# A change to a kernel

A Trainium2 kernel in raw Bass. Each change is traced through the code before it is run; then its result is given, and at the end why.

## The inputs

From the reference program:

~~~python
kernel_name = 'mk_seq_postln_d1_jaxref_r8_65ff3b'
~~~

The reference program's inputs, by name, type and shape:

~~~text
L0_attn_hidden_states: float32 [2, 1024, 128]
L0_attn_Wq: float32 [128, 128]
L0_attn_bq: float32 [128]
L0_attn_Wk: float32 [128, 128]
L0_attn_bk: float32 [128]
L0_attn_Wv: float32 [128, 128]
L0_attn_bv: float32 [128]
L0_ffn_ln1_g: float32 [128]
L0_ffn_ln1_b: float32 [128]
L0_ffn_ln2_g: float32 [128]
L0_ffn_ln2_b: float32 [128]
L0_ffn_wq: float32 [128, 128]
L0_ffn_bq: float32 [128]
L0_ffn_wk: float32 [128, 128]
L0_ffn_bk: float32 [128]
L0_ffn_wv: float32 [128, 128]
L0_ffn_bv: float32 [128]
L0_ffn_wo: float32 [128, 128]
L0_ffn_bo: float32 [128]
L0_ffn_gate_w: float32 [128, 8]
L0_ffn_gate_b: float32 [8]
L0_ffn_w1: float32 [8, 128, 512]
L0_ffn_b1: float32 [8, 512]
L0_ffn_w2: float32 [8, 512, 128]
L0_ffn_b2: float32 [8, 128]
~~~

## The kernel

This version passes the check below. Parts that the changes do not touch are left out, as marked.

~~~python
from contextlib import ExitStack
import numpy as np
import concourse.bass as bass
from concourse import mybir
ALU = mybir.AluOpType
ACT = mybir.ActivationFunctionType
AX_X = mybir.AxisListType.X
F32 = mybir.dt.float32
I32 = mybir.dt.int32
BF16 = mybir.dt.bfloat16
P = 128
B, SEQ, HS = 2, 1024, 128
H, D = 16, 8
BLK = 64
TT = SEQ // P
G = B * TT
E, F = 8, 512
FC = F // P
PAIRS = H // 2
UNITS = B * PAIRS
# ... lines 21 to 27 left out
SCALE = float(np.float32(1.0 / np.sqrt(D)))
EPS = 1e-5
ROOT_STEPS = 3
NQ = 4
ROWS6 = 6 * D
ROWS9 = ROWS6 + 3
# ... lines 34 to 40 stand in the diff
    return BLK * {0: 0, SEQ // BLK - 1: 1, 1: SEQ // BLK - 1}.get(i, i)
def heads_of(u):
    p, odd = divmod(u % PAIRS, 2)
    return 4 * p + odd, 4 * p + 2 + odd
class Layer:
# ... lines 46 to 56 stand in the diff
    L.kinds = ["full"]
# ... lines 58 to 75 stand in the diff
    def single_v(h, e, j, col):
        o = j // 2 * P
        return [(h, j % 2, e, (col, BLK), "upp", block_col(2 * j - 1) // P, o),
                (h, j % 2, e, (col, BLK), "low", block_col(2 * j + 2) // P, o + BLK)]
    t1, t6 = block_col(2) // P, block_col(13) // P
    first = [dict(n=512, mms=[(ALL, i * P, (t * P, P), (0, 1, 0, P)) for i, t in enumerate(range(4 * s, 4 * s + 4))])
             for s in range(2)]
    odd = dict(n=512, mms=[(ALL, 0, (0, P), (P, 4, 2 * P, P))])
    even = dict(n=512, mms=[(ALL, 0, (0, P), (2 * P, 3, 2 * P, P)),
# ... lines 85 to 87 left out
                            (UPP, 448, (block_col(1), BLK), (t7 + BLK, 1, 0, BLK))])
    own = dict(n=512, mms=[(ALL, (j - 1) * P, (j * P, P), (j * P, 1, 0, P)) for j in range(1, 5)])
    rest = dict(n=512, mms=[(ALL, (j - 5) * P, (j * P, P), (j * P, 1, 0, P)) for j in (5, 6)] +
# ... lines 91 to 96 stand in the diff
        dict(last=1, mms=both(lambda h: [(h, 0, 0, (0, P), "full", 0, 0), (h, 1, 1, (0, 512), "full", 0, 0)] +
                              [(h, 0, 0, (t * P, P), "full", t, 0) for t in range(1, 4)])),
        dict(last=3, mms=both(lambda h: [(h, 0, 2, (0, P), "full", 4, 0), (h, 1, 3, (384, BLK), "low", TT - 1, 384),
# ... lines 100 to 103 left out
        dict(last=4, mms=both(lambda h: [(h, j % 2, 4, ((j - 1) * P, P), "full", j, j // 2 * P) for j in range(1, 5)])),
        dict(last=5, mms=both(lambda h: [(h, j % 2, 5, ((j - 5) * P, P), "full", j, j // 2 * P) for j in (5, 6)] +
                              [x for a, b_ in ((1, 2), (3, 4))
                               for pair in zip(single_v(h, 5, a, 2 * P + (a - 1) * BLK),
                                               single_v(h, 5, b_, 2 * P + (b_ - 1) * BLK)) for x in pair])),
        dict(last=6, mms=both(lambda h: [x for pair in zip(single_v(h, 6, 5, 0), single_v(h, 6, 6, BLK)) for x in pair]))]
    L.kinds = ["full", "low", "upp"]
    return L
def mark_ends(L):
    flat = [(g, i, m[:2]) for g, gr in enumerate(L.av_groups) for i, m in enumerate(gr["mms"])]
    first, final = {}, {}
    for g, i, key in flat:
        first.setdefault(key, (g, i))
        final[key] = (g, i)
    for g, gr in enumerate(L.av_groups):
        gr["mms"] = [m + (first[m[:2]] == (g, i), final[m[:2]] == (g, i)) for i, m in enumerate(gr["mms"])]
    return L
QKV_STEPS = [("XT", 0, 0), ("XT", 1, 2)] + \
# ... lines 122 to 128 left out
NORM_STEPS = [("RES", 0, 0)] + [("SUM", (0, i), 4 + i) for i in range(TT // 2)] + [("ROOT", 0, 8)] + \
    [("SCALE", (0, i), 13 + i) for i in range(TT // 2)] + [("SUM", (1, i), 17 + i) for i in range(TT // 2)] + \
    [("ROOT", 1, 21)] + [("SCALE", (1, i), 26 + i) for i in range(TT // 2)] + [("AFFINE", 0, 29), ("AFFINE", 1, 32)]
POST_STEPS = [("CT", 0, 0), ("CT", 1, 2), ("WO", 0, 4), ("WO", 1, 6)] + \
# ... lines 133 to 202 stand in the diff
        def pb(name, shape, dt=F32):
            return ctx.enter_context(nc.psum_tensor(name, shape, dt))
        def sem(name):
            return ctx.enter_context(nc.semaphore(name))
        X = sb("X", [P, G, HS])
        X1 = sb("X1", [P, G, HS])
        CTX = sb("CTX", [P, TT, B, H * D])
        XT = sb("XT", [P, G * P])
        HN2 = sb("HN2", [P, G, ROW])
        VST = sb("VST", [P, TT, B, H * D])
        QS = sb("QS", [P, B, NSLOT, 2, SEQ], BF16)
        QKT = sb("QKT", [P, NQ, 2, SEQ], BF16)
        TQ = [sb(f"TQ{i}", [P, 512]) for i in range(4)]
        WRAW = sb("WRAW", [P, 3, HS])
        WQKV = sb("WQKV", [P, 3 * HS])
        WF = sb("WF", [P, 3 * HS])
        BQK = sb("BQK", [P, 2, 2])
        BV = sb("BV", [P, 2, HS])
        WO = sb("WO", [P, HS])
# ... lines 222 to 224 left out
        B1R = sb("B1R", [E * FC, P])
        IDF = sb("IDF", [P, P])
# ... lines 227 to 233 stand in the diff
        OS = sb("OS", [P, 512])
        RS = sb("RS", [P, 32])
# ... lines 236 to 263 left out
        XSB = QKT[:].rearrange("p i w t -> p (i w t)").bitcast(F32)[:, 0:SLOTS * ROW].rearrange("p (s n) -> p s n", n=ROW)
# ... lines 265 to 267 left out
        HT = [work[:, o + i * F:o + (i + 1) * F] for i in range(ROUND)]
# ... lines 269 to 271 left out
        WC = [free[:, (E + i) * WEXP:(E + i + 1) * WEXP] for i in range(2)] + \
# ... lines 273 to 275 left out
        ID1 = [sb(f"ID1{i}", [P, 1], mybir.dt.uint32) for i in range(ROUND)]
        MOE = CTX[:].rearrange("p t b c -> p (t b) c")
# ... lines 278 to 299 stand in the diff
        s_res = sem("s_res"); s_newton = sem("s_newton"); s_aff = sem("s_aff")
        s_woe = sem("s_woe"); s_oh = sem("s_oh"); s_xt = sem("s_xt"); s_xte = sem("s_xte")
        s_count = sem("s_count"); s_pos = sem("s_pos"); s_zero = sem("s_zero"); s_zeroed = sem("s_zeroed")
        s_tri = sem("s_tri"); s_jc = sem("s_jc"); s_we = sem("s_we"); s_scat = sem("s_scat")
        s_xs = [sem(f"s_xs{i}") for i in range(SLOTS // 8)]
        s_wc = sem("s_wc"); s_h = sem("s_h"); s_hte = sem("s_hte"); s_ids = sem("s_ids")
        s_y = sem("s_y"); s_ye = sem("s_ye"); s_id = sem("s_id")
        s_back = [sem(f"s_back{i}") for i in range(ROUND)]; s_moe = [sem(f"s_moe{b}") for b in range(B)]
        s_fin = sem("s_fin"); s_fin1 = sem("s_fin1")
# ... lines 309 to 329 stand in the diff
            w, half = k
            return 2 * half + (1 - w)
        def part(b, w, slot, half):
            return QS[:, b, slot, w, half * 512:(half + 1) * 512]
# ... lines 334 to 336 left out
        def root_steps(eng, ops, s, count, v, y, t):
            for i in range(ROOT_STEPS):
                for j, ins in enumerate((lambda: ops.tensor_tensor(t, y, y, ALU.mult),
# ... lines 340 to 342 left out
                    ins().then_inc(s, 1)
                    eng.wait_ge(s, count + 4 * i + j + 1)
        block = ctx.enter_context(nc.Block())
        @block.sync
        def _(sp):
# ... lines 348 to 366 left out
            sp.dma_start(GB[:], gate_b.partition_broadcast(P)).then_inc(s_small, 16)
            for i, v in enumerate((ln1_g, ln1_b, ln2_g, ln2_b, fbo)):
                sp.dma_start(ROWS[:, i, :], v.partition_broadcast(P)).then_inc(s_small, 16)
            sp.dma_start(B1R[:], b1.rearrange("e (c f) -> (e c) f", f=P)).then_inc(s_small, 16)
            sp.wait_ge(s_zero, 1)
# ... lines 372 to 374 left out
            def do(kind, li, u, k):
                v = UNITS * li + u
                if kind == "LOAD":
                    b = u // PAIRS
                    if u % PAIRS == 0:
                        if (li, b) == (0, 0):
                            sp.wait_ge(s_first, 4 * 3)
                        else:
                            sp.wait_ge(s_split4, 6 * 4 * (2 * li + b))
# ... lines 384 to 390 stand in the diff
                                     ).then_inc(s_load[v % NQ], 16)
                if kind == "MT":
                    wait_out(sp, (kind, li, u, k))
                    for h in range(2):
                        row = 64 * h + ROWS6
                        sp.dma_start(QKT[row:row + 3, v % NQ, 0, :].rearrange("s (t q) -> s t q", t=TT),
                                     MT[v % 2][h * 3 * TT:(h + 1) * 3 * TT, :]).then_inc(s_mrow[v % 2], 16)
            for act_ in ACTS:
                do(*act_)
            for i in range(NQ):
                sp.wait_ge(s_load[i], 32 * (2 * UNITS // NQ))
            sp.dma_start(WA[:, :, 0:F], w1.rearrange("e h f -> h e f")).then_inc(s_we, 16)
# ... lines 403 to 405 left out
            sp.dma_start(WA[:, :, B2_AT:B1_AT], b2.rearrange("e n -> (e n)").partition_broadcast(P)
                         .rearrange("p (e n) -> p e n", n=HS)).then_inc(s_we, 16)
# ... lines 408 to 429 left out
        def _(pool):
# ... lines 431 to 459 left out
            def do(kind, li, u, k):
                v = UNITS * li + u
                if kind == "PJQ" and (li, u) == (0, 0):
                    w, half = k
# ... lines 464 to 467 left out
                if kind in ("P0", "P1", "P2", "P3", "P4"):
                    w, half = k
                    i = piece(li, u, k)
                    c = 6 * (4 * (2 * li + u - 1) + i)
                    hi, mid, lo = (Q_HI, Q_MID, Q_LO) if w == 0 else (K_HI, K_MID, K_LO)
# ... lines 473 to 513 left out
                if kind == "V":
                    L, b = LAYERS[li], u // PAIRS
                    if u % PAIRS == 0:
                        wait_out(pool, ("PJV", li, b, 1))
                    wait(pool, s_av, before(NAV, v - 1))
                    h0 = heads_of(u)[0]
                    src = VST[:, :, b, :].rearrange("p t (r d) -> p t r d", d=D)[:, :, h0:h0 + 3:2, :]
                    for i, kd in enumerate(L.kinds):
# ... lines 522 to 536 stand in the diff
                    pool.wait_ge(s_split, c + 2)
                    nc.gpsimd.tensor_copy(m[:, :, 1, :], r).then_inc(s_split, 1)
                    pool.wait_ge(s_split, c + 3)
                    nc.gpsimd.tensor_tensor(m[:, :, 2, :], r, m[:, :, 1, :], ALU.subtract).then_inc(s_split, 1)
# ... lines 541 to 563 left out
                    pool.indirect_dma_start(out=YS, out_offset=bass.IndirectOffsetOnAxis(ap=ID1[i][:], axis=0),
                                            in_=YT[i], in_offset=None).then_inc(s_back[i], 16)
# ... lines 566 to 573 stand in the diff
            scaled = [False]
            def do(kind, li, u, k):
                v = UNITS * li + u
                if kind == "EXP" and not scaled[0]:
                    act.wait_ge(s_small, 16 * 12)
                    nc.scalar.mul(WF[:, 0:HS], WF[:, 0:HS], SCALE).then_inc(s_wready, 1)
# ... lines 580 to 622 stand in the diff
            with act.Fori(0, SLOTS // ROUND) as r:
                for i in range(ROUND):
# ... lines 625 to 628 left out
                    nc.scalar.copy(WC[i].unsqueeze(1), WA[:, bass.ds(e, 1), :]).then_inc(s_wc, 1)
# ... lines 630 to 635 left out
        def _(dve):
            chain = [0]
            def link(ins):
                chain[0] += 1
                ins.then_inc(s_dve, 1)
                dve.wait_ge(s_dve, chain[0])
            def step(ins):
                chain[0] += 1
                ins.then_inc(s_dve, 1)
# ... lines 645 to 651 left out
            def do(kind, li, u, k):
                v = UNITS * li + u
                if kind == "PJQ" and (li, u) == (0, 0):
                    w, half = k
# ... lines 656 to 663 stand in the diff
                    nc.vector.tensor_tensor(part(u, w, lo[0], half), TQ[i][:], part(u, w, mid[0], half),
                                            ALU.subtract).then_inc(s_first, 1)
                    nc.vector.tensor_copy(part(u, w, mid[1], half), part(u, w, mid[0], half)).then_inc(s_first, 1)
                if kind == "PJV":
                    if li == 1:
# ... lines 669 to 676 stand in the diff
                    if li == 1 and k[0] == 0:
                        dve.wait_ge(s_res, u + 1)
# ... lines 679 to 681 left out
                    wait(dve, s_norm, TT * n if k[0] == 0 else TT * n - TT + 2 * k[1] + 2)
                    tiles = (2 * k[1], 2 * k[1] + 1)
# ... lines 684 to 706 left out
                if kind == "AFFINE" and (li, u) == (2, 1):
                    dve.wait_ge(s_norm, TT * (4 + u) + 4 * k + 4)
                    xb = HN2[:, TT + 4 * k:TT + 4 * k + 4, 0:HS]
                    link(nc.vector.tensor_tensor(xb, xb, ROWS[:, 2:3, :].broadcast_to([P, 4, HS]), ALU.mult))
# ... lines 711 to 752 stand in the diff
                                            cells[:, :, 0:D].rearrange("p (t r) d -> p t r d", r=4),
                                            RS[:].rearrange("p (t r) -> p t r", r=4).unsqueeze(3).broadcast_to([P, TT, 4, D]),
                                            ALU.mult).then_inc(s_dread, 1)
            for act_ in ACTS:
                do(*act_)
            wait_out(dve, ("GATE", 2, 1, 0))
# ... lines 759 to 830 left out
            for b in range(B):
                g0, g1 = b * TT, (b + 1) * TT
# ... lines 833 to 845 left out
                nc.vector.tensor_scalar(NMR[:, g0:g1], NMR[:, g0:g1], -1.0, None, ALU.mult).then_inc(s_stat, 1)
# ... lines 847 to 850 left out
        @block.tensor
        def _(pe):
# ... lines 853 to 865 stand in the diff
                if n == 1:
                    return line[:, c0:c0 + width]
                cells = line.rearrange("r (c q) -> r c q", q=width)
                i, by = c0 // width, apart // width
                return cells[:, i:i + by * (n - 1) + 1:by, :]
            def spread(ps, of):
                return ps if of[1] == 1 else ps.rearrange("p (c q) -> p c q", c=of[1])
            def do(kind, li, u, k):
                v = UNITS * li + u
                if kind == "XT":
                    if li == 0:
                        pe.wait_ge(s_x[u], 16 * 5)
                    else:
                        pe.wait_ge(s_src, 2 * u + k + 1)
# ... lines 880 to 886 stand in the diff
                    if (li, u) == (1, 0):
                        pe.wait_ge(s_wready, 3)
                        pe.wait_ge(s_small, 16 * 12)
# ... lines 890 to 957 stand in the diff
                    if k == 0:
# ... lines 959 to 965 stand in the diff
                                        PR[:, (before(NX, v) + e) % RING, h, c0:c0 + cn],
                                        start=first and v % 2 == 0, stop=final and v % 2 == 1,
                                        skip_group_check=True, tile_position=(0, r))
                    ins.then_inc(s_av, 1)
                if kind == "MT":
# ... lines 971 to 987 stand in the diff
            pe.wait_ge(s_tri, 3)
            oh = OH[:].rearrange("p g e -> p (g e)")
            pe.matmul(PO[:, 0:G * E], TRI[:], oh, start=True, stop=True).then_inc(s_count, 1)
            pe.matmul(RB[0][:, 0:G * E], ONES[:], oh, start=True, stop=True).then_inc(s_count, 1)
            pe.matmul(RB[0][:, 2 * P:2 * P + 1], TRI[:], ONES[:, 0:1], start=True, stop=True).then_inc(s_count, 1)
            for q in range(SLOTS // 4):
                pe.wait_ge(s_xs[q // 2], 16)
                wait(pe, s_xte, q - 1)
                for t in range(4):
                    ins = pe.transpose(XB[q % 2][:, t * P:(t + 1) * P], XSB[:, 4 * q + t, 0:HS], IDF[:])
                ins.then_inc(s_xt, 1)
# ... lines 999 to 1002 left out
            with pe.Fori(0, SLOTS // ROUND) as r:
                for step_, i in MOE_ORDER:
                    n = r * ROUND + i
                    if step_ == "w1":
                        pe.wait_ge(s_wc, n + 1)
                        pe.wait_ge(s_hte, (n + 1) * FC)
                        for f in range(FC):
                            ins = pe.matmul(TB[i][:, f * P:(f + 1) * P], WC[i][:, f * P:(f + 1) * P],
                                            XST[:, bass.ds(n * P, P)], start=True, stop=True)
                        ins.then_inc(s_h, 1)
                    else:
                        pe.wait_ge(s_hte, (n + ROUND + 1) * FC)
                        pe.wait_ge(s_ye, n + 1)
                        for f in range(FC):
                            ins = pe.matmul(YB[i], HT[i][:, f * P:(f + 1) * P],
# ... lines 1018 to 1024 left out
def kernel(**inputs):
# ... lines 1026 to 1031 left out
    for name in _NAMES:
        a = _np.ascontiguousarray(inputs[name])
        arrays[f"in_{name}_dram"] = a
        args.append(nc.dram_tensor(f"in_{name}_dram", a.shape, _mybir.dt.from_np(a.dtype), kind="ExternalInput").ap())
    args.append(nc.dram_tensor("out_0_dram", (B, SEQ, HS), F32, kind="ExternalOutput").ap())
# ... lines 1037 to 1039 left out
~~~

## The check

Each version is built for the chip and then run in the instruction-level simulator with its race detector on. The run must end, and the outputs must be finite and agree with the reference within bounds. A version can fail by a data race, a semaphore race, a deadlock, NaN or inf, wrong values, a read of memory that it has not written, or a refusal by the build. The simulator fills memory that was never written with NaN and refuses most reads of bytes that still belong to an earlier tile. The race detector takes semaphore waits and drains, with what follows from them, as order. Queue order serves between TensorE's matmuls and transposes, except in the row-tile case below; on another engine it does not order a compute instruction's write after an earlier compute instruction's read, whatever the distance. It also counts as data races, when nothing orders them, two engines on one PSUM bank and 32-partition quadrant, reads included; two matmuls from different row tiles of one tiling mode into one bank and quadrant; and two Pool instructions in which different Q7 cores both read or both write the same 16 partitions, the cores being counted from each operand's start partition. A wait on an engine's compute instruction covers its earlier compute instructions. Most reads of SBUF or PSUM bytes last written under another tensor's name are refused, padding included.

## Change 1, to the kernel above

~~~diff
--- before.py
+++ after.py
@@ -34,7 +34,7 @@
 NSLOT = 6
 Q_HI, Q_MID, Q_LO = (0, 1, 2), (3, 4), (5,)
 K_HI, K_MID, K_LO = (0, 3, 5), (1, 4), (2,)
-NR = 3
+NR, NE = 2, 3
 RING = 8
 ALL, LOW, UPP = (0, P), (0, BLK), (BLK, P)
 def block_col(i):
@@ -46,11 +46,11 @@
     pass
 def full_layer():
     L = Layer()
-    L.max_steps = [dict(n=512, col=(k, t), mms=[(ALL, 0, (t * P, P), (k * 512, 1, 0, 512))])
-                   for t in range(TT) for k in range(2)]
-    L.halves = TT
+    L.max_acts = [dict(tiles=(t,), n=1024, mms=[(ALL, k * 512, (t * P, P), (k * 512, 1, 0, 512)) for k in range(2)])
+                  for t in range(TT)]
     L.exp_steps = [dict(n=512, mms=[(ALL, 0, (kt * P, P), (a * P, 4, 2 * P, P))])
                    for kt in range(TT) for a in range(2)]
+    L.exp_acts = [(2 * kt, 2 * kt + 1) for kt in range(TT)]
     L.av_groups = [dict(last=2 * kt + 1,
                         mms=[(h, a, 2 * kt + a, (0, 512), "full", kt, 0) for a in range(2) for h in range(2)])
                    for kt in range(TT)]
@@ -58,18 +58,17 @@
     return L
 def block_layer():
     L = Layer()
-    L.max_steps = [dict(n=512, col=(k, 0), mms=[(ALL, 0, (0, P), (k * 512, 1, 0, 512))]) for k in range(2)]
-    for j in range(1, TT - 1):
-        L.max_steps.append(dict(n=320, col=(0, j), mms=[
-            (ALL, 0, (j * P, P), (0, 2, j * P, P)),
-            (LOW, 2 * P, (j * P, BLK), (block_col(2 * j - 1), 1, 0, BLK)),
-            (UPP, 2 * P, (j * P + BLK, BLK), (block_col(2 * j + 2), 1, 0, BLK))]))
     t7 = (TT - 1) * P
-    L.max_steps.append(dict(n=256, col=(0, TT - 1), mms=[
+    L.max_acts = [dict(tiles=(0,), n=1024, mms=[(ALL, k * 512, (0, P), (k * 512, 1, 0, 512)) for k in range(2)])]
+    for j in range(1, TT - 1, 2):
+        L.max_acts.append(dict(tiles=(j, j + 1), n=320, mms=[m for i in (0, 1) for m in [
+            (ALL, 512 * i, ((j + i) * P, P), (0, 2, (j + i) * P, P)),
+            (LOW, 512 * i + 2 * P, ((j + i) * P, BLK), (block_col(2 * (j + i) - 1), 1, 0, BLK)),
+            (UPP, 512 * i + 2 * P, ((j + i) * P + BLK, BLK), (block_col(2 * (j + i) + 2), 1, 0, BLK))]]))
+    L.max_acts.append(dict(tiles=(TT - 1,), n=256, mms=[
         (ALL, 0, (t7, P), (0, 1, 0, P)),
         (LOW, P, (t7, BLK), (block_col(13), 1, 0, P)),
         (UPP, P, (t7 + BLK, BLK), (block_col(2), 2, block_col(1) - block_col(2), BLK))]))
-    L.halves = 1
     def single(j, col):
         return [(LOW, col, (block_col(2 * j + 2), BLK), (j * P + BLK, 1, 0, BLK)),
                 (UPP, col, (block_col(2 * j - 1), BLK), (j * P, 1, 0, BLK))]
@@ -91,6 +90,7 @@
                 [m for j in range(1, 5) for m in single(j, 2 * P + (j - 1) * BLK)])
     ends = dict(n=P, mms=[m for j in (5, 6) for m in single(j, (j - 5) * BLK)])
     L.exp_steps = [first[0], odd, first[1], even, own, rest, ends]
+    L.exp_acts = [(0, 1), (2, 3), (4, 5), (6,)]
     def both(f):
         return [x for pair in zip(f(0), f(1)) for x in pair]
     L.av_groups = [
@@ -133,70 +133,75 @@
     [("SUM", (0, i), 8 + i) for i in range(TT // 2)] + [("ROOT", 0, 12)] + \
     [("SCALE", (0, i), 17 + i) for i in range(TT // 2)] + [("AFFINE", 0, 20), ("AFFINE", 1, 23), ("NT", 0, 26),
                                                            ("NT", 1, 28), ("GATE", 0, 31)]
-MAX_LEN = (9.0, 20.5)
+UNIT_LEN = (9.0, 19.2)
 LEAD = 7.0
 START = 17.0
 def between(steps, li, b, t0, pace=1.0):
     return [(t0 + pace * t, 9, kind, li, b, k) for kind, k, t in steps]
 def plan(layers):
-    max_at, exp_at = [], []
+    beats, max_at = [], []
     t = START
     for v in range(2 * UNITS):
+        n = 2 * len(layers[v // UNITS].max_acts)
         max_at.append(t)
-        t += MAX_LEN[v // UNITS]
+        beats += [t + i * UNIT_LEN[v // UNITS] / n for i in range(n)]
+        t += UNIT_LEN[v // UNITS]
     max_at.append(t)
-    for v in range(2 * UNITS):
-        exp_at.append(max_at[v + 1] + LEAD)
-    exp_at.append(exp_at[-1] + 17.0)
-    acts = []
+    beats += [t + 1.1 * i for i in range(60)]
+    acts, exp_at, exp_end, i = [], [], [], 0
     for v in range(2 * UNITS):
         li, u = divmod(v, UNITS)
         L = layers[li]
-        n = len(L.max_steps)
-        pace = MAX_LEN[li] / n
-        acts += [(max_at[v] + m * pace, 3, "MAX", li, u, m) for m in range(n)]
+        n = 2 * len(L.max_acts)
+        acts += [(max_at[v] + j * UNIT_LEN[li] / n, 3, "MAX", li, u, divmod(j, 2)) for j in range(n)]
         acts += [(max_at[v] - (6.0 if u % PAIRS else 1.0), 7, "LOAD", li, u, 0)]
-        acts += [(max_at[v + 1] + 0.5, 2, "CB", li, u, 0), (max_at[v + 1] + 0.6, 2, "MS", li, u, 0),
-                 (max_at[v + 1] + 3.2, 4, "MT", li, u, 0)]
-        n = len(L.exp_steps)
-        pace = min((exp_at[v + 1] - exp_at[v]) / n, 1.6)
-        acts += [(exp_at[v] + e * pace, 1, "EXP", li, u, e) for e in range(n)]
-        acts += [(exp_at[v] + gr["last"] * pace + 2.6, 5, "AV", li, u, g) for g, gr in enumerate(L.av_groups)]
-        end = exp_at[v] + L.av_groups[-1]["last"] * pace + 2.6
-        acts += [((exp_at[v - 2] + (exp_at[v - 1] - exp_at[v - 2]) + 4.5) if v > 1 else 2.0 + v, 8, "V", li, u, 0)]
+        acts += [(max_at[v + 1] + 0.6, 2, "MS", li, u, 0), (max_at[v + 1] + 2.6, 2, "MT", li, u, 0)]
+        first = min(j for j, at in enumerate(beats) if at >= max_at[v + 1] + LEAD - 0.5)
+        i = max(i, first + first % 2)
+        exp_at.append(beats[i])
+        ready = {}
+        for j, steps in enumerate(L.exp_acts):
+            for h in (1, 0):
+                acts.append((beats[i], 4, "EXP", li, u, (j, h)))
+                i += 1
+            for e in steps:
+                ready[e] = beats[i + 1] + 0.4
+        acts += [(ready[gr["last"]], 5, "AV", li, u, g) for g, gr in enumerate(L.av_groups)]
+        exp_end.append(ready[L.av_groups[-1]["last"]] + 0.2)
         if u % 2:
-            acts += [(end + 0.5, 6, "OE", li, u // 2, 0), (end + 2.2, 6, "OT", li, u // 2, 0)]
+            acts += [(exp_end[v] + 0.5, 6, "OE", li, u // 2, 0), (exp_end[v] + 2.2, 6, "OT", li, u // 2, 0)]
+    for v in range(2 * UNITS):
+        li, u = divmod(v, UNITS)
+        acts += [(exp_end[v - 2] + 0.1 if v > 1 else 2.0 + v, 8, "V", li, u, 0)]
     acts += between(FIRST_STEPS, 0, 0, 0)
     acts += between(QKV_STEPS, 0, 1, START + 12, 1.1)
-    acts += between(NORM_STEPS, 1, 0, exp_at[PAIRS] + 4.5, 0.65)
-    acts += between(QKV_STEPS, 1, 0, exp_at[PAIRS] + 27, 0.8)
-    acts += between(NORM_STEPS, 1, 1, exp_at[UNITS] + 12, 1.5)
-    acts += between(QKV_STEPS, 1, 1, exp_at[UNITS] + 72, 1.5)
-    acts += between(POST_STEPS, 2, 0, exp_at[UNITS + PAIRS] + 10, 1.5)
-    acts += between(POST_STEPS, 2, 1, exp_at[2 * UNITS] + 100, 1)
+    acts += between(NORM_STEPS, 1, 0, exp_end[PAIRS - 1] + 2.5, 0.65)
+    acts += between(QKV_STEPS, 1, 0, exp_end[PAIRS - 1] + 25, 0.8)
+    acts += between(NORM_STEPS, 1, 1, exp_end[UNITS - 1] + 4, 1.5)
+    acts += between(QKV_STEPS, 1, 1, exp_end[UNITS - 1] + 64, 1.5)
+    acts += between(POST_STEPS, 2, 0, exp_end[UNITS + PAIRS - 1] + 4, 1.5)
+    acts += between(POST_STEPS, 2, 1, exp_end[2 * UNITS - 1] + 100, 1)
     acts.sort(key=lambda a: a[:2])
-    for kind in ("MAX", "EXP", "AV", "MT", "V", "OE", "OT", "LOAD"):
-        mine = [a[3:] for a in acts if a[2] == kind]
-        assert mine == sorted(mine), kind
     return [a[2:] for a in acts]
+BY_DVE = ("MAX", "MT", "OT", "PJV", "WO", "GATE")
 BY_ACT = ("XT", "CT", "NT", "PJQ")
-RINGED = ("MAX", "MT", "OT", "XT", "PJQ", "PJV", "CT", "WO", "NT", "GATE")
-def ring_table(acts):
-    table, order, count = {}, [], {"act": 0, "dve": 0}
-    for kind, li, u, k in acts:
-        if kind not in RINGED:
-            continue
-        for h in range(2 if kind == "MAX" else 1):
-            by = "act" if kind in BY_ACT and (kind, li, u) != ("PJQ", 0, 0) else "dve"
-            count[by] += 1
-            table[kind, li, u, k, h] = (len(order), by, count[by])
-            order.append((by, count[by]))
-    return table, order
+def ring_tables(acts, layers):
+    dve, act = {}, {}
+    for key in acts:
+        kind, li, u, k = key
+        if kind == "EXP":
+            for e in layers[li].exp_acts[k[0]]:
+                act[kind, li, u, (e, k[1])] = len(act)
+        elif kind in BY_DVE or key[:3] == ("PJQ", 0, 0):
+            dve[key] = len(dve)
+        elif kind in BY_ACT:
+            act[key] = len(act)
+    return dve, act
 def build(nc, x, Wq, bq, Wk, bk, Wv, bv, ln1_g, ln1_b, ln2_g, ln2_b, fwq, fbq, fwk, fbk, fwv, fbv, fwo, fbo,
           gate_w, gate_b, w1, b1, w2, b2, out):
     LAYERS = [mark_ends(block_layer()), mark_ends(full_layer())]
     ACTS = plan(LAYERS)
-    TABLE, ORDER = ring_table(ACTS)
+    DRING, ARING = ring_tables(ACTS, LAYERS)
     with ExitStack() as ctx:
         def sb(name, shape, dt=F32):
             return ctx.enter_context(nc.sbuf_tensor(name, shape, dt))
@@ -227,7 +232,7 @@
         IDB = sb("IDB", [P, P], BF16)
         VB = [sb(f"VB{i}", [P, 3, TT, 2, 32]) for i in range(2)]
         PR = sb("PR", [P, RING, 2, 512])
-        NM = [sb(f"NM{i}", [P, 2, 2, TT]) for i in range(2)]
+        NM = [sb(f"NM{i}", [P, 2, TT]) for i in range(2)]
         NRM = [sb(f"NRM{i}", [P, 2, TT]) for i in range(2)]
         MS = [sb(f"MS{i}", [P, 2, 3, TT], BF16) for i in range(2)]
         MT = [sb(f"MT{i}", [6 * TT, P], BF16) for i in range(2)]
@@ -278,22 +283,22 @@
         ZERO = work[:, 0:8 * ROW]
         XS = nc.dram_tensor("sorted_rows", (SLOTS * P, ROW), F32).ap()
         YS = nc.dram_tensor("results", (ROUND * P + G * P, HS), F32).ap()
-        EX = [pb(f"EX{i}", [P, 2, 512]) for i in range(2)]
-        RB = [pb(f"RB{i}", [P, 512]) for i in range(NR)]
+        EX = [pb(f"EX{i}", [P, 512]) for i in range(NE)]
+        RB = [pb(f"RB{i}", [P, 1024]) for i in range(NR)]
         PO = pb("PO", [P, 512])
-        YB = [EX[0][:, 0, 0:HS], EX[0][:, 1, 0:HS], EX[1][:, 0, 0:HS], EX[1][:, 1, 0:HS]]
-        TB = [RB[0], PO, RB[1], RB[2]]
-        XB = [EX[0][:, i, :] for i in range(2)]
+        YB = [EX[0][:, 0:HS], EX[1][:, 0:HS], EX[2][:, 0:HS], PO[:, 0:HS]]
+        TB = [RB[i][:, k * 512:(k + 1) * 512] for i in range(NR) for k in range(2)]
+        XB = [EX[i][:] for i in range(2)]
         s_x = [sem(f"s_x{b}") for b in range(B)]; s_w = sem("s_w"); s_b = sem("s_b")
         s_ones = sem("s_ones"); s_small = sem("s_small"); s_out = sem("s_out")
         s_ident = sem("s_ident"); s_init = sem("s_init"); s_const = sem("s_const"); s_rank = sem("s_rank")
         s_wt = sem("s_wt"); s_wready = sem("s_wready"); s_bscaled = sem("s_bscaled")
         s_src = sem("s_src")
-        s_fill = sem("s_fill"); s_dread = sem("s_dread"); s_aread = sem("s_aread")
+        s_dfill = sem("s_dfill"); s_dread = sem("s_dread"); s_afill = sem("s_afill"); s_aread = sem("s_aread")
         s_hi = sem("s_hi"); s_first = sem("s_first"); s_split4 = sem("s_split4")
         s_load = [sem(f"s_load{i}") for i in range(NQ)]
-        s_cb = sem("s_cb"); s_split = sem("s_split"); s_mrow = [sem(f"s_mrow{i}") for i in range(2)]
-        s_sc = sem("s_sc"); s_exp = sem("s_exp"); s_v = sem("s_v")
+        s_split = sem("s_split"); s_mrow = [sem(f"s_mrow{i}") for i in range(2)]
+        s_v = sem("s_v")
         s_av = sem("s_av"); s_oe = sem("s_oe"); s_rs = sem("s_rs")
         s_dve = sem("s_dve")
         s_var = sem("s_var"); s_stat = sem("s_stat"); s_norm = sem("s_norm")
@@ -309,21 +314,25 @@
         NX = [len(L.exp_steps) for L in LAYERS]
         NAV = [len(L.av_groups) for L in LAYERS]
         NKD = [len(L.kinds) for L in LAYERS]
-        NMX = [len(L.max_steps) for L in LAYERS]
+        LAST_MAX = [(len(L.max_acts) - 1, 1) for L in LAYERS]
+        LAST_EXP = [(len(L.exp_steps) - 1, 0) for L in LAYERS]
         def before(per, v):
             return per[0] * min(v, UNITS) + per[1] * max(v - UNITS, 0)
-        def ring(key, h=0):
-            return TABLE[key + (h,)][0]
         def wait(eng, s, value):
             if value > 0:
                 eng.wait_ge(s, value)
-        def wait_out(eng, key, h=0):
-            _, by, count = TABLE[key + (h,)]
-            eng.wait_ge(s_aread if by == "act" else s_dread, count)
-        def filled(eng, key, h=0):
-            n = ring(key, h)
-            eng.wait_ge(s_fill, n + 1)
-            return RB[n % NR]
+        def wait_out(eng, key):
+            if key in DRING:
+                eng.wait_ge(s_dread, DRING[key] + 1)
+            else:
+                eng.wait_ge(s_aread, ARING[key] + 1)
+        def wait_filled(eng, key):
+            if key in DRING:
+                eng.wait_ge(s_dfill, DRING[key] + 1)
+            else:
+                eng.wait_ge(s_afill, ARING[key] + 1)
+        def bank(key):
+            return RB[DRING[key] % NR] if key in DRING else EX[ARING[key] % NE]
         def av_group_of(li, e):
             return [i for i, gr in enumerate(LAYERS[li].av_groups) if gr["last"] >= e][0]
         def piece(li, b, k):
@@ -384,7 +393,8 @@
                     if v < NQ:
                         sp.wait_ge(s_ones, 2)
                     else:
-                        sp.wait_ge(s_sc, before(NX, v - NQ + 1))
+                        old = (v - NQ) // UNITS
+                        wait_filled(sp, ("EXP", old, (v - NQ) % UNITS, LAST_EXP[old]))
                     for h, head in enumerate(heads_of(u)):
                         sp.dma_start(QKT[64 * h:64 * h + ROWS6, v % NQ, :, :].rearrange("r w t -> r (w t)"),
                                      QS[head * D:(head + 1) * D, b, :, :, :].rearrange("d s w t -> d (s w t)")
@@ -522,15 +532,14 @@
                         lo, hi = {"full": ALL, "low": LOW, "upp": UPP}[kd]
                         nc.gpsimd.tensor_copy(VB[v % 2][lo:hi, i, :, :, 16 * (v % 2):16 * (v % 2) + D],
                                               src[lo:hi]).then_inc(s_v, 1)
-                        if lo == 0 and i + 1 < len(L.kinds) or lo:
+                        if len(L.kinds) > 1:
                             pool.wait_ge(s_v, before(NKD, v) + i + 1)
                 if kind == "MS":
-                    a, r, m = NM[v % 2][:, 0], NRM[v % 2][:], MS[v % 2]
+                    a, r, m = NM[v % 2][:], NRM[v % 2][:], MS[v % 2]
                     c = 4 * v
-                    pool.wait_ge(s_cb, v + 1)
+                    wait_out(pool, ("MAX", li, u, LAST_MAX[li]))
                     if v > 1:
-                        before2 = divmod(v - 2, UNITS)
-                        pool.wait_ge(s_fill, ring(("MT",) + before2 + (0,)) + 1)
+                        wait_filled(pool, ("MT",) + divmod(v - 2, UNITS) + (0,))
                     nc.gpsimd.tensor_copy(m[:, :, 0, :], a).then_inc(s_split, 1)
                     pool.wait_ge(s_split, c + 1)
                     nc.gpsimd.tensor_tensor(r, a, m[:, :, 0, :], ALU.subtract).then_inc(s_split, 1)
@@ -566,8 +575,8 @@
         @block.scalar
         def _(act):
             act.wait_ge(s_wt, 3)
-            nc.scalar.mul(WQKV[:, 0:HS], EX[0][:, 0, 0:HS], SCALE).then_inc(s_wready, 1)
-            nc.scalar.copy(WQKV[:, HS:3 * HS], EX[0][:, 0, HS:3 * HS]).then_inc(s_wready, 1)
+            nc.scalar.mul(WQKV[:, 0:HS], EX[0][:, 0:HS], SCALE).then_inc(s_wready, 1)
+            nc.scalar.copy(WQKV[:, HS:3 * HS], EX[0][:, HS:3 * HS]).then_inc(s_wready, 1)
             act.wait_ge(s_b, 16 * 6)
             nc.scalar.mul(BQK[:, :, 0:1], BQK[:, :, 0:1], SCALE).then_inc(s_bscaled, 1)
             act.wait_ge(s_bscaled, 1)
@@ -580,43 +589,47 @@
                     act.wait_ge(s_zeroed, 16 * (SLOTS // 8))
                     scaled[0] = True
                 if kind in ("XT", "CT", "NT"):
-                    ps = filled(act, (kind, li, u, k))
+                    ps = bank((kind, li, u, k))
+                    wait_filled(act, (kind, li, u, k))
                     q = 2 * u + k
                     nc.scalar.copy(XT[:, q * 512:(q + 1) * 512], ps[:]).then_inc(s_aread, 1)
                 if kind == "PJQ":
-                    ps = filled(act, (kind, li, u, k))
+                    ps = bank((kind, li, u, k))[:, 0:512]
+                    wait_filled(act, (kind, li, u, k))
                     w, half = k
                     i = piece(li, u, k)
                     bias = BQK[:, li, w:w + 1]
                     if (li, u) == (0, 0):
-                        nc.scalar.activation(part(u, w, (Q_HI, K_HI)[w][0], half), ps[:], ACT.Identity,
+                        nc.scalar.activation(part(u, w, (Q_HI, K_HI)[w][0], half), ps, ACT.Identity,
                                              bias=bias).then_inc(s_hi, 1)
                     else:
                         n = 4 * (2 * li + u - 1) + i
                         if n >= 4:
                             act.wait_ge(s_split4, 6 * (n - 4) + 4)
-                        nc.scalar.activation(TQ[i][:], ps[:], ACT.Identity, bias=bias).then_inc(s_aread, 1)
+                        nc.scalar.activation(TQ[i][:], ps, ACT.Identity, bias=bias).then_inc(s_aread, 1)
                 if kind == "EXP":
-                    L = LAYERS[li]
-                    n = L.exp_steps[k]["n"]
-                    e = before(NX, v) + k
-                    act.wait_ge(s_sc, e + 1)
-                    if e >= RING:
-                        old = e - RING
-                        ov = old // NX[0] if old < UNITS * NX[0] else UNITS + (old - UNITS * NX[0]) // NX[1]
-                        act.wait_ge(s_av, before(NAV, ov) + av_group_of(ov // UNITS, old - before(NX, ov)) + 1)
-                    nc.scalar.activation(PR[:, e % RING, :, 0:n], EX[e % 2][:, :, 0:n], ACT.Exp).then_inc(s_exp, 1)
+                    j, h = k
+                    for e in LAYERS[li].exp_acts[j]:
+                        n = LAYERS[li].exp_steps[e]["n"]
+                        at = before(NX, v) + e
+                        if at >= RING:
+                            old = at - RING
+                            ov = old // NX[0] if old < UNITS * NX[0] else UNITS + (old - UNITS * NX[0]) // NX[1]
+                            act.wait_ge(s_av, before(NAV, ov) + av_group_of(ov // UNITS, old - before(NX, ov)) + 1)
+                        key = (kind, li, u, (e, h))
+                        wait_filled(act, key)
+                        nc.scalar.activation(PR[:, at % RING, h, 0:n], bank(key)[:, 0:n], ACT.Exp).then_inc(s_aread, 1)
                 if kind == "OE":
                     pair = UNITS // 2 * li + u
                     act.wait_ge(s_av, before(NAV, 2 * pair + 2))
                     if pair:
-                        act.wait_ge(s_fill, ring(("OT",) + divmod(pair - 1, UNITS // 2) + (0,)) + 1)
+                        wait_filled(act, ("OT",) + divmod(pair - 1, UNITS // 2) + (0,))
                     nc.scalar.copy(OS[:], PO[:]).then_inc(s_oe, 1)
             for act_ in ACTS:
                 do(*act_)
             act.wait_ge(s_wt, 4)
             nc.scalar.copy(WA[:, :, B1_AT:WEXP],
-                           EX[1][:, 0, 0:E * FC].rearrange("p (e c) -> p e c", e=E)).then_inc(s_wready, 1)
+                           EX[1][:, 0:E * FC].rearrange("p (e c) -> p e c", e=E)).then_inc(s_wready, 1)
             act.wait_ge(s_pos, 3)
             act.wait_ge(s_wready, 4)
             act.wait_ge(s_we, 16 * (2 + FC))
@@ -656,8 +669,9 @@
                     i = piece(li, u, k)
                     hi, mid, lo = (Q_HI, Q_MID, Q_LO) if w == 0 else (K_HI, K_MID, K_LO)
                     dve.wait_ge(s_hi, i + 1)
-                    ps = filled(dve, (kind, li, u, k))
-                    nc.vector.scalar_tensor_tensor(TQ[i][:], ps[:], BQK[:, li, w:w + 1], part(u, w, hi[0], half),
+                    ps = bank((kind, li, u, k))[:, 0:512]
+                    wait_filled(dve, (kind, li, u, k))
+                    nc.vector.scalar_tensor_tensor(TQ[i][:], ps, BQK[:, li, w:w + 1], part(u, w, hi[0], half),
                                                    ALU.add, ALU.subtract).then_inc(s_dread, 1)
                     wait_out(dve, (kind, li, u, k))
                     link(nc.vector.tensor_copy(part(u, w, mid[0], half), TQ[i][:]))
@@ -669,8 +683,9 @@
                         dve.wait_ge(s_v, NKD[0] * PAIRS * (u + 1))
                     if (li, u, k) == (0, 0, 0):
                         dve.wait_ge(s_b, 16 * 6)
-                    ps = filled(dve, (kind, li, u, k))
-                    nc.vector.tensor_tensor(VST[:, 4 * k:4 * k + 4, u, :], ps[:].rearrange("p (t c) -> p t c", t=4),
+                    ps = bank((kind, li, u, k))[:, 0:512]
+                    wait_filled(dve, (kind, li, u, k))
+                    nc.vector.tensor_tensor(VST[:, 4 * k:4 * k + 4, u, :], ps.rearrange("p (t c) -> p t c", t=4),
                                             BV[:, li:li + 1, :].broadcast_to([P, 4, HS]), ALU.add).then_inc(s_dread, 1)
                 if kind == "SUM":
                     src, n = (X, X1)[k[0]], 2 * u + k[0]
@@ -711,42 +726,43 @@
                     nc.vector.tensor_tensor(xb, xb, ROWS[:, 3:4, :].broadcast_to([P, 4, HS]), ALU.add).then_inc(s_src, 1)
                 if kind == "WO":
                     g0 = u * TT + 4 * k
-                    ps = filled(dve, (kind, li, u, k))
-                    nc.vector.tensor_tensor(X[:, g0:g0 + 4, :], ps[:].rearrange("p (t c) -> p t c", t=4),
+                    ps = bank((kind, li, u, k))[:, 0:512]
+                    wait_filled(dve, (kind, li, u, k))
+                    nc.vector.tensor_tensor(X[:, g0:g0 + 4, :], ps.rearrange("p (t c) -> p t c", t=4),
                                             X1[:, g0:g0 + 4, :], ALU.add).then_inc(s_dread, 1)
                     wait_out(dve, (kind, li, u, k))
                     nc.vector.tensor_tensor(X[:, g0:g0 + 4, :], X[:, g0:g0 + 4, :],
                                             ROWS[:, 4:5, :].broadcast_to([P, 4, HS]), ALU.add).then_inc(s_woe, 1)
                 if kind == "GATE":
-                    ps = filled(dve, (kind, li, u, k))
+                    ps = bank((kind, li, u, k))
+                    wait_filled(dve, (kind, li, u, k))
                     nc.vector.tensor_tensor(LG[:, u * TT:(u + 1) * TT, :],
                                             ps[:, 0:TT * E].rearrange("p (g e) -> p g e", e=E),
                                             GB[:].unsqueeze(1).broadcast_to([P, TT, E]), ALU.add).then_inc(s_dread, 1)
                 if kind == "MAX":
-                    st = LAYERS[li].max_steps[k]
-                    kh, t = st["col"]
-                    for h in range(2):
-                        if k == 0 and h == 0:
-                            wait(dve, s_split, 4 * (v - 1))
-                        ps = filled(dve, (kind, li, u, k), h)
-                        nc.vector.tensor_reduce(NM[v % 2][:, kh, h, t:t + 1], ps[:, 0:st["n"]], AX_X, ALU.max,
-                                                negate=True).then_inc(s_dread, 1)
-                if kind == "CB":
-                    L = LAYERS[li]
-                    wait_out(dve, ("MAX", li, u, NMX[li] - 1), 1)
-                    m = NM[v % 2][:, :, :, 0:L.halves]
-                    nc.vector.tensor_tensor(m[:, 0], m[:, 0], m[:, 1], ALU.min).then_inc(s_cb, 1)
+                    m, h = k
+                    st = LAYERS[li].max_acts[m]
+                    if k == (0, 0):
+                        wait(dve, s_split, 4 * (v - 1))
+                    n, tiles = st["n"], st["tiles"]
+                    ps = bank((kind, li, u, k))
+                    ps = ps[:, 0:n] if len(tiles) == 1 else ps[:].rearrange("p (t c) -> p t c", t=2)[:, :, 0:n]
+                    wait_filled(dve, (kind, li, u, k))
+                    nc.vector.tensor_reduce(NM[v % 2][:, h, tiles[0]:tiles[-1] + 1], ps, AX_X, ALU.max,
+                                            negate=True).then_inc(s_dread, 1)
                 if kind == "MT":
-                    ps = filled(dve, (kind, li, u, k))
+                    ps = bank((kind, li, u, k))
+                    wait_filled(dve, (kind, li, u, k))
                     wait(dve, s_mrow[v % 2], 32 * (v // 2))
                     nc.vector.tensor_copy(MT[v % 2][:], ps[:].bitcast(BF16)[0:6 * TT, 0:P]).then_inc(s_dread, 1)
                 if kind == "OT":
                     pair = UNITS // 2 * li + u
                     b, p = divmod(u, PAIRS // 2)
-                    ps = filled(dve, (kind, li, u, k))
+                    ps = bank((kind, li, u, k))[:, 0:512]
+                    wait_filled(dve, (kind, li, u, k))
                     if pair:
                         wait_out(dve, ("OT",) + divmod(pair - 1, UNITS // 2) + (0,))
-                    cells = ps[:].rearrange("p (r d) -> p r d", d=16)
+                    cells = ps.rearrange("p (r d) -> p r d", d=16)
                     nc.vector.reciprocal(RS[:], cells[:, :, D]).then_inc(s_rs, 1)
                     dve.wait_ge(s_rs, pair + 1)
                     nc.vector.tensor_tensor(CTX[:, :, b, 4 * p * D:4 * (p + 1) * D].rearrange("p t (r d) -> p t r d", d=D),
@@ -853,13 +869,15 @@
             pe.wait_ge(s_ident, 2)
             pe.wait_ge(s_w, 16 * 3)
             for i in range(3):
-                pe.transpose(EX[0][:, 0, i * P:(i + 1) * P], WRAW[:, i, :], IDF[:]).then_inc(s_wt, 1)
-            def claim(key, h=0):
-                n = ring(key, h)
-                if n >= NR:
-                    by, count = ORDER[n - NR]
-                    pe.wait_ge(s_aread if by == "act" else s_dread, count)
-                return RB[n % NR]
+                pe.transpose(EX[0][:, i * P:(i + 1) * P], WRAW[:, i, :], IDF[:]).then_inc(s_wt, 1)
+            def claim(key):
+                if key in DRING:
+                    wait(pe, s_dread, DRING[key] - NR + 1)
+                else:
+                    wait(pe, s_aread, ARING[key] - NE + 1)
+                return bank(key)
+            def filling(key):
+                return s_dfill if key in DRING else s_afill
             def columns(v, h, w, rows, of):
                 c0, n, apart, width = of
                 line = QKT[64 * h:64 * h + rows, v % NQ, w, :]
@@ -880,7 +898,7 @@
                     ps = claim((kind, li, u, k))
                     for t in range(4):
                         ins = pe.transpose(ps[:, t * P:(t + 1) * P], X[:, u * TT + 4 * k + t, :], IDF[:])
-                    ins.then_inc(s_fill, 1)
+                    ins.then_inc(filling((kind, li, u, k)), 1)
                 if kind in ("PJQ", "PJV"):
                     if (li, u) == (0, 0):
                         pe.wait_ge(s_wready, 2)
@@ -890,68 +908,42 @@
                     W = (WQKV, WF)[li]
                     half = k[1] if kind == "PJQ" else k
                     wait_out(pe, ("XT", li, u, half))
-                    ps = claim((kind, li, u, k))
+                    ps = claim((kind, li, u, k))[:, 0:512]
                     g0 = u * TT + 4 * half
                     if kind == "PJQ":
-                        ins = pe.matmul(ps[:], W[:, k[0] * HS:(k[0] + 1) * HS], XT[:, g0 * P:(g0 + 4) * P],
+                        ins = pe.matmul(ps, W[:, k[0] * HS:(k[0] + 1) * HS], XT[:, g0 * P:(g0 + 4) * P],
                                         start=True, stop=True)
                     else:
                         for t in range(4):
                             ins = pe.matmul(ps[:, t * P:(t + 1) * P], XT[:, (g0 + t) * P:(g0 + t + 1) * P],
                                             W[:, 2 * HS:3 * HS], start=True, stop=True)
-                    ins.then_inc(s_fill, 1)
+                    ins.then_inc(filling((kind, li, u, k)), 1)
                 if kind == "CT":
                     wait_out(pe, ("OT", 1, PAIRS // 2 * (u + 1) - 1, 0))
                     ps = claim((kind, li, u, k))
                     for t in range(4):
                         ins = pe.transpose(ps[:, t * P:(t + 1) * P], CTX[:, 4 * k + t, u, :], IDF[:])
-                    ins.then_inc(s_fill, 1)
+                    ins.then_inc(filling((kind, li, u, k)), 1)
                 if kind == "WO":
                     wait_out(pe, ("CT", li, u, k))
                     ps = claim((kind, li, u, k))
                     for t in range(4):
                         g = u * TT + 4 * k + t
                         ins = pe.matmul(ps[:, t * P:(t + 1) * P], XT[:, g * P:(g + 1) * P], WO[:], start=True, stop=True)
-                    ins.then_inc(s_fill, 1)
+                    ins.then_inc(filling((kind, li, u, k)), 1)
                 if kind == "NT":
                     pe.wait_ge(s_src, 4 + 2 * u + k + 1)
                     ps = claim((kind, li, u, k))
                     for t in range(4):
                         ins = pe.transpose(ps[:, t * P:(t + 1) * P], HN2[:, u * TT + 4 * k + t, 0:HS], IDF[:])
-                    ins.then_inc(s_fill, 1)
+                    ins.then_inc(filling((kind, li, u, k)), 1)
                 if kind == "GATE":
                     wait_out(pe, ("NT", li, u, 1))
                     ps = claim((kind, li, u, k))
                     for t in range(TT):
                         g = u * TT + t
                         ins = pe.matmul(ps[:, t * E:(t + 1) * E], XT[:, g * P:(g + 1) * P], GW[:], start=True, stop=True)
-                    ins.then_inc(s_fill, 1)
-                if kind == "MAX":
-                    if k == 0:
-                        pe.wait_ge(s_load[v % NQ], 32 * (v // NQ + 1))
-                    st = LAYERS[li].max_steps[k]
-                    for h in range(2):
-                        ps = claim((kind, li, u, k), h)
-                        for (r0, r1), c, (l0, ln), of in st["mms"]:
-                            o = ps[r0:r1, c:c + of[1] * of[3]]
-                            ins = pe.matmul(spread(o, of), columns(v, h, 0, ROWS6, (l0, 1, 0, ln)),
-                                            columns(v, h, 1, ROWS6, of), start=True, stop=True)
-                        ins.then_inc(s_fill, 1)
-                if kind == "EXP":
-                    e = before(NX, v) + k
-                    if k == 0:
-                        pe.wait_ge(s_mrow[v % 2], 32 * (v // 2 + 1))
-                    if e == 0:
-                        pe.wait_ge(s_wready, 2)
-                    wait(pe, s_exp, e - 1)
-                    mms = LAYERS[li].exp_steps[k]["mms"]
-                    for i in range(len(mms)):
-                        for h in range(2):
-                            (r0, r1), c, (l0, ln), of = mms[i]
-                            o = EX[e % 2][r0:r1, h, c:c + of[1] * of[3]]
-                            ins = pe.matmul(spread(o, of), columns(v, h, 1, ROWS9, (l0, 1, 0, ln)),
-                                            columns(v, h, 0, ROWS9, of), start=True, stop=True)
-                    ins.then_inc(s_sc, 1)
+                    ins.then_inc(filling((kind, li, u, k)), 1)
                 if kind == "AV":
                     L = LAYERS[li]
                     gr = L.av_groups[k]
@@ -959,7 +951,7 @@
                         pe.wait_ge(s_v, before(NKD, v + 1))
                         if v % 2 == 0:
                             wait(pe, s_oe, v // 2)
-                    pe.wait_ge(s_exp, before(NX, v) + gr["last"] + 1)
+                    wait_out(pe, ("EXP", li, u, (gr["last"], 0)))
                     for h, a, e, (c0, cn), kd, t, o, first, final in gr["mms"]:
                         r = 64 * a + 32 * h
                         ins = pe.matmul(PO[r:r + 32, o:o + cn], VB[v % 2][:, L.kinds.index(kd), t, h, :],
@@ -971,17 +963,55 @@
                     pe.wait_ge(s_split, 4 * (v + 1))
                     ps = claim((kind, li, u, k))
                     pe.transpose(ps[:].bitcast(BF16)[0:6 * TT, 0:P], MS[v % 2][:].rearrange("p h s t -> p (h s t)"),
-                                 IDB[:]).then_inc(s_fill, 1)
+                                 IDB[:]).then_inc(s_dfill, 1)
                 if kind == "OT":
                     pe.wait_ge(s_oe, UNITS // 2 * li + u + 1)
                     ps = claim((kind, li, u, k))
                     for c in range(4):
                         ins = pe.transpose(ps[:, c * P:(c + 1) * P], OS[:, c * P:(c + 1) * P], IDF[:])
-                    ins.then_inc(s_fill, 1)
-            for act_ in ACTS:
-                do(*act_)
-            pe.wait_ge(s_exp, before(NX, 2 * UNITS))
-            pe.transpose(EX[1][:, 0, 0:E * FC], B1R[:], IDF[0:E * FC, 0:E * FC]).then_inc(s_wt, 1)
+                    ins.then_inc(s_dfill, 1)
+            def scores(mx, ex):
+                mms, xms = [], []
+                if mx:
+                    _, li, u, (m, h) = mx
+                    v = UNITS * li + u
+                    if (m, h) == (0, 0):
+                        pe.wait_ge(s_load[v % NQ], 32 * (v // NQ + 1))
+                    mms = LAYERS[li].max_acts[m]["mms"]
+                if ex:
+                    _, xli, xu, (j, xh) = ex
+                    xv = UNITS * xli + xu
+                    if (j, xh) == (0, 1):
+                        pe.wait_ge(s_mrow[xv % 2], 32 * (xv // 2 + 1))
+                    xms = [(e, i, mm) for e in LAYERS[xli].exp_acts[j]
+                           for i, mm in enumerate(LAYERS[xli].exp_steps[e]["mms"])]
+                for i in range(max(len(mms), len(xms))):
+                    if i < len(mms):
+                        ps = claim(mx) if i == 0 else bank(mx)
+                        (r0, r1), c, (l0, ln), of = mms[i]
+                        ins = pe.matmul(spread(ps[r0:r1, c:c + of[1] * of[3]], of), columns(v, h, 0, ROWS6, (l0, 1, 0, ln)),
+                                        columns(v, h, 1, ROWS6, of), start=True, stop=True)
+                        if i == len(mms) - 1:
+                            ins.then_inc(s_dfill, 1)
+                    if i < len(xms):
+                        e, n, ((r0, r1), c, (l0, ln), of) = xms[i]
+                        key = ("EXP", xli, xu, (e, xh))
+                        ps = claim(key) if n == 0 else bank(key)
+                        ins = pe.matmul(spread(ps[r0:r1, c:c + of[1] * of[3]], of), columns(xv, xh, 1, ROWS9, (l0, 1, 0, ln)),
+                                        columns(xv, xh, 0, ROWS9, of), start=True, stop=True)
+                        if i == len(xms) - 1 or xms[i + 1][0] != e:
+                            ins.then_inc(s_afill, 1)
+            for i, act_ in enumerate(ACTS):
+                kinds = [a[0] for a in ACTS[max(i - 1, 0):i + 2]]
+                if act_[0] == "MAX":
+                    scores(act_, ACTS[i + 1] if kinds[-1] == "EXP" and i + 1 < len(ACTS) else None)
+                elif act_[0] == "EXP":
+                    if kinds[0] != "MAX":
+                        scores(None, act_)
+                else:
+                    do(*act_)
+            pe.wait_ge(s_aread, len(ARING))
+            pe.transpose(EX[1][:, 0:E * FC], B1R[:], IDF[0:E * FC, 0:E * FC]).then_inc(s_wt, 1)
             pe.wait_ge(s_oe, UNITS)
             wait_out(pe, ("GATE", 2, 1, 0))
             pe.wait_ge(s_oh, 1)
~~~

### Trace

1. Hunks in order.
- Constants: `NR, NE = 2, 3`. RB becomes two [P,1024] slots, EX three [P,512] slots.
- Layers: `max_steps`/`halves` become `max_acts`; `exp_acts` group the EXP steps.
- `plan`: new beats, EXP keyed `(j, h)`, times taken from `exp_end`.
- `ring_tables`: DRING (RB, s_dfill/s_dread) and ARING (EX, s_afill/s_aread).
- NM shrinks to [P,2,TT]; PSUM tensors, YB, TB and XB are re-cut; s_fill, s_cb, s_sc, s_exp are removed.
- SP LOAD waits on s_afill; Pool V and MS waits change.
- ACT: set-up reads of `EX[0]`; XT/CT/NT and PJQ other than that of (0,0) read EX; EXP runs per `h`.
- DVE: MAX reduces up to 1024 columns; CB is gone.
- PE: new claim, `scores` interleaves MAX and EXP, B1R transpose into `EX[1]`.

2. PSUM space. EX takes 3 × 2 KiB, RB takes 2 × 4 KiB, PO takes 2 KiB: 16 KiB, all 8 banks and no more. Each matmul stays in one bank: MAX columns are `k * 512` plus 512, or `512 * i` plus at most 320. This closes.

3. Does the MAX reduction cover the right columns? Block tiles 1 and 2 give `ps[:].rearrange("p (t c) -> p t c", t=2)[:, :, 0:n]` with n=320, output `NM[..][:, h, 1:3]`; the matmuls write 0:256 plus 64 columns on each partition half at offsets 0 and 512. All 320 are written. Tile 7 takes 256, tile 0 takes 1024. The full layer takes 1024 per tile, so the former minimum of two halves is not needed. NM is filled for h = 0, 1 and t = 0..7. It is a VectorE read with a single PSUM input, which is legal.

4. NM order. MAX (0,0) waits `s_split >= 4 * (v - 1)`, so unit v-2's split is over before slot v%2 is rewritten. MS waits `wait_out(pool, ("MAX", li, u, LAST_MAX[li]))`, with (4,1) or (7,1), the last DVE reduction. Closed by that wait. The V condition is unchanged in effect: three kinds always waited, one kind never did.

5. Ring counts. EXP act (0,1) with h=1 makes ARING entries (0,1),(1,1); then h=0 makes (0,0),(1,0). PE increments s_afill once per step in that order, and ACT increments s_aread once per entry. AV waits on entry (last,0), which follows (last,1). Each of the four semaphores is incremented by one engine in ACTS order, so no semaphore race appears here.

6. Does merging a MAX with the following EXP deadlock? `scores(act_, ACTS[i + 1] ...)` issues both, and the EXP is skipped later because `kinds[0] == "MAX"`. An EXP claim at entry n waits s_aread >= n-2, an entry earlier in ACTS. ACT needs an AV eight steps back: in the full layer, step 8 needs group 0, whose time is just after the first act's two beats. Units take 10 beats for 8 EXP beats in the block layer and 16 for 16 in the full layer. OE lies at exp_end + 0.5; the next unit's first AV is at least two beats after the previous `ready`, thus later. No cycle follows.

7. LOAD. Unit 4 waits for the fill of unit 0's EXP step (6,0); PE issued unit 0's MAX and all its other EXP matmuls before. QKT slot 0 is free then. Closed. PR slot reuse keeps its s_av wait.

8. First use of the EX ring. PE set-up: `pe.transpose(EX[0][:, i * P:(i + 1) * P], WRAW[:, i, :], IDF[:]).then_inc(s_wt, 1)` for i = 0..2. ACT then runs `act.wait_ge(s_wt, 3)`, `nc.scalar.mul(WQKV[:, 0:HS], EX[0][:, 0:HS], SCALE).then_inc(s_wready, 1)` and the copy of `EX[0][:, HS:3 * HS]`, giving s_wready = 2. Which instruction next writes EX[0]?

9. ARING entry 0 must be found. `BY_ACT` is XT, CT, NT, PJQ, plus EXP; PJQ of (0,0) is put in DRING. FIRST_STEPS is left out, but every PJQ and PJV of (0,0) has `wait_out(pe, ("XT", li, u, half))`, so an XT of (0,0) must precede them. EXP starts past time 17, and QKV of batch 1 starts at 29. Entry 0 is therefore an XT of (0,0), and `EX[ARING[key] % NE]` is EX[0].

10. What does that XT wait for on PE? `if li == 0: pe.wait_ge(s_x[u], 16 * 5)`, then `claim`: `wait(pe, s_aread, ARING[key] - NE + 1)` is a value of -2, and `wait` emits nothing for it. Then `pe.transpose(ps[:, t * P:(t + 1) * P], X[...], IDF[:])` writes all four 128-column pieces of EX[0], including the 384 that ACT is reading.

11. Is there another order? The `pe.wait_ge(s_wready, 2)` for (0,0) stands under `if kind in ("PJQ", "PJV")`, after the XT in PE order. The removed line `if e == 0: pe.wait_ge(s_wready, 2)` guarded the old EX use, and the old XT lay in RB. s_x[0] counts input loads; their issuing lines are left out, but nothing printed ties them to s_wready. The printed start of the scalar block issues no DMA before these reads. PE's own order covers only the two sets of PE writes, not ACT's reads. Thus the XT transpose and the WQKV reads of EX[0] are unordered, on the same bytes and in all four quadrants of one bank. The Trainium skill's PSUM page says that the hardware neither arbitrates nor stalls two engines on one bank and quadrant, and that colliding reads mostly return wrong data.

12. Remaining places. MT, OT, WO and GATE claim RB after DVE's read two entries back; the bf16 view of RB keeps MT inside its bank. At the tail, B1R goes into `EX[1]`, which ACT reads, and `XB[1]` is now also `EX[1]`; PE's q=1 transpose waits only for s_xs among the printed waits. Whether s_xs follows that ACT read rests on left-out lines, so this is only a second suspicion.

13. Ranking: the EX[0] conflict comes at the very start and depends on no late schedule choice. If the overwrite lands early WQKV would be wrong too, but the unordered access is met first. Forecast: a data race between the first XT transposes and ScalarE's reads of the transposed weights in EX[0].

Verdict before the run: it fails with a data race (chance of passing: 5 in 100).

### Result

The version failed with a data race.

~~~text
PsumBankConflict: PSUM bank conflict (core 0): PE WRITE(EX0) and the earlier Activation READ(EX0) both use PSUM bank 0, partitions 0-31, and nothing orders them: the earlier instruction is Activation instruction #2 and engine PE is only synchronized with Activation instructions through #0.
Prior Instruction I-1255 : ACT TensorCopy out=[dt.float32@WQKV_set+128:[[384, 128], [1, 256]]] in=[dt.float32@EX0_set+128:[[512, 128], [1, 256]]]  update:S[s_wready]++1
Current Instruction I-5385 :  PE Matmult wait:S[s_x0]>=80 out=[dt.float32@EX0_set:[[512, 128], [1, 128]]] in=[dt.float32@IDF_set:[[128, 128], [1, 128]], dt.float32@X_set:[[2048, 128], [1, 128]]] start_tensor_calc=True stop_tensor_calc=True is_transpose=True tile_size=(128, 128) tile_position=(0, 0) 
~~~

## Trying a fix

Steps 8 to 11 found it: I-5385, waiting only for `s_x0` at 80, writes EX0 after I-1255, Activation instruction #2, reads it. PE must wait for `s_wready` 2. Step 12's B1R read of `EX[1]` needs the like wait, for 4, before `XB[1]`.

~~~diff
--- before.py
+++ after.py
@@ -871,4 +871,5 @@
             for i in range(3):
                 pe.transpose(EX[0][:, i * P:(i + 1) * P], WRAW[:, i, :], IDF[:]).then_inc(s_wt, 1)
+            pe.wait_ge(s_wready, 2)
             def claim(key):
                 if key in DRING:
@@ -1013,4 +1014,5 @@
             pe.wait_ge(s_aread, len(ARING))
             pe.transpose(EX[1][:, 0:E * FC], B1R[:], IDF[0:E * FC, 0:E * FC]).then_inc(s_wt, 1)
+            pe.wait_ge(s_wready, 4)
             pe.wait_ge(s_oe, UNITS)
             wait_out(pe, ("GATE", 2, 1, 0))
~~~

The mul and the copy out of `EX[0]` raise `s_wready` to 2, so no XT transpose can precede them; both need only the three `s_wt` increments already issued. The tail read raises it to 4 after `s_wt` 4, also issued before the new wait, so no cycle arises. The main risk is a hidden conflict among the re-cut tail banks, whose readers are partly left out, or in the new schedule. Chance of passing: 74 in 100.

The patched version passed the check.

The pass confirms that PE's wait for `s_wready` 2 orders the XT transposes after both set-up reads (not run on a chip). It cures the fault and keeps both rings; PE gives up running ahead of those reads, and the same wait could stand before the first XT claim. The tail wait for 4 was not tested alone. The cause's "needs the like wait" guesses at left-out lines: step 12 left it a suspicion.

## Why change 1 failed

The rule is that two engines on one PSUM bank and quadrant need an order between them; it is in the check and on the Trainium skill's PSUM page. Before the change XT used RB, and the first EXP into EX waited `if e == 0: pe.wait_ge(s_wready, 2)`. A chip would be exposed to `PSUM_COLLISION` and wrong weights if the two accesses overlap (not run).

The trace in hindsight. Steps 9 to 11 decided it, and they hold.

Step 6's beat counts are right: the block layer has five `max_acts`, so 10 beats, and four `exp_acts`, so 8. It misplaces one time: group 0 of the full layer does not come just after the first act's two beats. `ready[e] = beats[i + 1] + 0.4` is taken when `i` is already past those two, so group 0 comes 0.4 after the second act's second beat. That is still before step 8's beat, so the conclusion of no cycle is not touched.

Step 9 inferred the XT from the PJQ and PJV wait because FIRST_STEPS is left out; step 11 leaned on unseen `s_x` lines. Step 12's doubt about the B1R transpose in `EX[1]` against `XB[1]` stays unproved: the patched version orders that pair with its wait for `s_wready` 4, and no run shows whether the left-out lines already did.

To carry over. When work is moved onto another PSUM ring, check each buffer's set-up use against the first ring entry placed there: early claims wait for nothing, so some other wait must order the set-up reads.
